# A change to a kernel

A Trainium2 kernel in raw Bass. Each change is traced through the code before it is run; then its result is given, and at the end why.

## The inputs

From the reference program:

~~~python
kernel_name = 'mk_seq_postln_d1_jaxref_r8_af33ec'
_drawn_inputs = setup_inputs
def setup_inputs(seed: int=0):
    np.random.seed(seed)
    _w = jnp.asarray
    def _L0_attn_setup():
        import jax, jax.numpy as jnp
        import numpy as np
        B, S, D = (4, 512, 128)
        key = jax.random.key(seed)
        ks = jax.random.split(key, 7)
        scale = 1.0 / np.sqrt(D)
        return {'x': jax.random.normal(ks[0], (B, S, D), dtype=jnp.float32), 'W_in': jax.random.normal(ks[1], (D, D), dtype=jnp.float32) * scale, 'W_select': jax.random.normal(ks[2], (D, D), dtype=jnp.float32) * scale, 'W_gate': jax.random.normal(ks[3], (D, D), dtype=jnp.float32) * scale, 'W_out': jax.random.normal(ks[4], (D, D), dtype=jnp.float32) * scale, 'W_delta': jax.random.normal(ks[5], (D, D), dtype=jnp.float32) * scale, 'log_a': jax.random.normal(ks[6], (D,), dtype=jnp.float32) * 0.1}
    _L0_attn_in = _L0_attn_setup()
    def _L0_ffn_setup():
        import jax, jax.numpy as jnp
        import numpy as np
        TOPK = 8
        BN_EPS = 1e-05
        key = jax.random.key(seed)
        ks = jax.random.split(key, 5)
        b, n, d = (2, 128, 128)
        h, nk, kd = (8, 32, 128)
        ne = nk * nk
        scale = 0.02
        return {'inputs': jax.random.normal(ks[0], (b, n, d), jnp.float32), 'gamma': jnp.ones((d,), jnp.float32), 'beta': jnp.zeros((d,), jnp.float32), 'w_q': jax.random.normal(ks[1], (2 * h * kd, d), jnp.float32) * scale, 'keys': jax.random.normal(ks[2], (h, nk, 2, kd), jnp.float32) * scale, 'key_in': jax.random.normal(ks[3], (ne, d), jnp.float32) * scale, 'key_out': jax.random.normal(ks[4], (ne, d), jnp.float32) * scale}
    _L0_ffn_in = _L0_ffn_setup()
    _d = {'L0_attn_x': _L0_attn_in['x'], 'L0_attn_W_in': _L0_attn_in['W_in'], 'L0_attn_W_select': _L0_attn_in['W_select'], 'L0_attn_W_gate': _L0_attn_in['W_gate'], 'L0_attn_W_out': _L0_attn_in['W_out'], 'L0_attn_W_delta': _L0_attn_in['W_delta'], 'L0_attn_log_a': _L0_attn_in['log_a'], 'L0_ffn_gamma': _L0_ffn_in['gamma'], 'L0_ffn_beta': _L0_ffn_in['beta'], 'L0_ffn_w_q': _L0_ffn_in['w_q'], 'L0_ffn_keys': _L0_ffn_in['keys'], 'L0_ffn_key_in': _L0_ffn_in['key_in'], 'L0_ffn_key_out': _L0_ffn_in['key_out']}
    _x0 = _d['L0_attn_x']
    _d['L0_attn_x'] = jax.random.normal(jax.random.fold_in(jax.random.key(seed), 1), (4, 1024, 128), dtype=_x0.dtype)
    del _x0
    return _d
def setup_inputs(seed=0):
    import zlib
    import numpy as np
    out = dict(_drawn_inputs(seed))
    spreads = {'L0_ffn_gamma': (1.0, 0.6), 'L0_ffn_beta': (0.0, 0.8)}
    factors = {'L0_attn_log_a': 7.388,
     'L0_ffn_w_q': 8.0,
     'L0_ffn_keys': 8.0,
     'L0_ffn_key_in': 8.0,
     'L0_ffn_key_out': 8.0}
    for name, (base, spread) in spreads.items():
        noise = np.random.default_rng([zlib.crc32(name.encode()), seed]).standard_normal(out[name].shape)
        drawn = base * np.exp(spread * noise) if base else spread * noise
        out[name] = jnp.asarray(drawn.astype(out[name].dtype))
    for name, factor in factors.items():
        out[name] = (out[name] * factor).astype(out[name].dtype)
    return out
~~~

## The kernel

This version passes the check below. Parts that the changes do not touch are left out, as marked.

~~~python
from contextlib import ExitStack
import concourse.bass as bass
from concourse import mybir
ALU = mybir.AluOpType
ACT = mybir.ActivationFunctionType
AX_X = mybir.AxisListType.X
F32 = mybir.dt.float32
F16 = mybir.dt.float16
U16 = mybir.dt.uint16
U32 = mybir.dt.uint32
I32 = mybir.dt.int32
P = 128
LN_EPS = 1e-5
BN_EPS = 1e-5
W_SCALE = 2.0 ** 14
RANK = 4096.0
CODE_BASE = 128
EXP_CAP = 40.0
LAG = 2
def seqffn_kernel(nc, x, w_in, w_select, w_gate, w_out, w_delta, log_a, gamma, beta, w_q, keys,
                  key_in, key_out, out):
    B, S, D = x.shape
    H, NK, _, KD = keys.shape
    NE = NK * NK
    TOPK = 8
    T = B * S // P
    CH = 4
    CW = CH * P
    NCH = T // CH
    RING = 4
    ROW_CH = S // CW
    ROWS = 2 * H
    RH = 2 * H
    NCAND = 20
    SL = H * TOPK
    NS = T // 2
    SW = 2 * P
    NI, NJ = 64, 16
    GL = 6
    GELU_STEP = (0,) + tuple(range(1, NS - 2, 2))
    JR = NJ // 2
# ... lines 42 to 44 left out
    with ExitStack() as ctx:
        def sb(name, shape, dt=F32):
            return ctx.enter_context(nc.sbuf_tensor(name, shape, dt))
        def sem(name):
            return ctx.enter_context(nc.semaphore(name))
        psum = ctx.enter_context(nc.psum_tensor("psum", [P, 8 * 512], F32))
        def bank(i):
            return psum[:, i * 512:(i + 1) * 512]
# ... lines 53 to 62 left out
        ko = sb("ko", [P, NJ, P])
# ... lines 64 to 66 left out
        WIDE = NCH * CW
# ... lines 68 to 74 left out
        nmr1 = sb("nmr1", [P, T])
        x1 = sb("x1", [P, T, P])
        x1T = sb("x1T", [P, T * P])
        bst = sb("bst", [P, NCH, 6])
# ... lines 79 to 96 left out
        exk = sb("exk", [P, RH, TOPK])
        zsum = sb("zsum", [P, RH])
        zinv = sb("zinv", [P, RH])
        wk = sb("wk", [P, RH, TOPK])
        codes = sb("codes", [P, 2, 2 * SL], U16)
        lists = sb("lists", [P, 4, 2 * SL], F16)
        listsT = sb("listsT", [P, 2, 4, P // 2], F16)
        XW, YW = P * NI // 2, P * NJ // 2
        hots = arena[:, 0:XW + 3 * YW].bitcast(F16)
        hotx = hots[:, 0:2 * XW].rearrange("p (g i s) -> p g i s", i=NI, s=2)
        hoty = hots[:, 2 * XW:2 * XW + 2 * YW].rearrange("p (g j s) -> p g j s", j=NJ, s=2)
        hotw = hots[:, 2 * XW + 2 * YW:].rearrange("p (w g j s) -> p w g j s", w=2, j=NJ, s=2)
        AW = NJ * P
        at_pn = XW + 3 * YW
        pn = arena[:, at_pn:at_pn + 3 * AW].rearrange("p (u j w) -> p u j w", u=3, j=NJ)
        at_gl = at_pn + 3 * AW
        gl = arena[:, at_gl:at_gl + GL * AW].rearrange("p (u j w) -> p u j w", u=GL, j=NJ)
        zf = nat[:, 0:CH, :]
        st2 = sb("st2", [P, CH, 6])
        mv2 = sb("mv2", [P, CH, 2])
# ... lines 117 to 129 left out
        b_w, b_m = (bank(7), bank(6), bank(3), bank(4), bank(5)), bank(1)
        b_x1T = tuple(bank(i) for i in (0, 1, 2, 3))
        b_sim, b_p, b_g = (bank(0), bank(1)), 2, (bank(4), bank(5))
        b_lists = bank(7)[:, 0:256].bitcast(F16)
        y2 = psum[:, 6 * 512:8 * 512].rearrange("p (e w) -> p e w", e=2)[:, :, 256:512].rearrange(
            "p e (m d) -> p e m d", m=2)
        y_last = psum[:, 4 * 512:6 * 512].rearrange("p (e w) -> p e w", e=2)[:, :, 0:P]
        names = """iota_done ld_w ld_wout ld_keys ld_experts ld_rest ld_x0 ld_x1 ld_x2 ld_x3 ld_x4 ld_x5 ld_x6 ld_x7 c_ident c_iota
            c_misc w_trn w_evac m_mm m_evac c_cols c_nega
            xT_mm xT_evac z_delta z_out zc_done e_done ln_done sp_done z_in z_sel z_gate decay_done
            sel_tanh tin_done sel_done gate_done upd_done scan_done gated y1_mm x1_sum st1_done mv1_done sd1
            rstd1_done nmr1_done             nrm nrm_act nrm_pool x1T_mm x1T_evac bst_done bmv_done bsd_done bsd_inv bsc_half bsc_mu bsc_done
            xn_done sim_mm sims_ready vals_done idx_done ixf_done cand_done top_done dif_done ex_done
            lo_done code_done dt_done sgn_done hi_done hi_copied picked_done exk_done codes_done z_done zinv_done
            wk_done whi_done wlo_done conv_done lists_mm lists_evac hoty_done hot_done
            p_mm p_evac g_mm gelu_done a_done a_tail y2_mm zf_done st2_done mv2_done sd2 rstd2_done nmr2_done
            out_done stored""".split()
        s = {n: sem(n) for n in names}
        def p_base(m, hf):
            return 0 if m * 2 + hf in (2 * NS - 3, 2 * NS - 1) else b_p
        W_GROUPS = ((0, 4), (4, 5), (5, 9), (9, 13), (13, 17))
        block = ctx.enter_context(nc.Block())
        def wait(eng, name, value):
            if value <= 0:
                return
            eng.wait_ge(s[name], value)
        def by_parity(cols):
            return cols.rearrange("d (m p e) -> d m e p", p=P, e=2)
        @block.sync
        def _(sp_eng):
            for c in range(NCH):
                sp_eng.dma_start(x1[:, c * CH:(c + 1) * CH, :].rearrange("p (m e) d -> p m e d", e=2),
                                 x_v[:, 2 * c:2 * c + 2]).then_inc(s[f"ld_x{c}"], 16)
                if c == 0:
                    for n, w in enumerate((w_delta, w_in, w_select, w_gate)):
                        sp_eng.dma_start(nat[:, n, :], w).then_inc(s["ld_w"], 16)
            for g in range(2):
                sp_eng.dma_start(nat[:, 5 + 2 * g:7 + 2 * g, :],
                                 keys[4 * g:4 * g + 4].rearrange("h k p d -> (h k) p d")).then_inc(s["ld_keys"], 16)
            sp_eng.dma_start(wq[:, :, :], w_q.rearrange("(r k) d -> k r d", k=P)).then_inc(s["ld_keys"], 16)
            for b in range(2):
                half = slice(64 * b, 64 * b + 64)
                sp_eng.dma_start(nat[half, 9:17, :],
                                 key_in.rearrange("(i c b) d -> b i c d", c=JR, b=2)[b]).then_inc(s["ld_experts"], 16)
                sp_eng.dma_start(ko[half, :, :],
                                 key_out.rearrange("(i j) d -> i j d", j=NJ)).then_inc(s["ld_experts"], 16)
            out_q = outb.rearrange("p (m e) d -> p m e d", e=2)
            for q in range(NCH - 1):
                wait(sp_eng, "out_done", q + 1)
                sp_eng.dma_start(out_v[:, 2 * q:2 * q + 2], out_q).then_inc(s["stored"], 16)
            for u in range(2):
                sp_eng.wait_ge(s["out_done"], NCH + u)
                sp_eng.dma_start(out_v[:, NS - 2 + u], out_q[:, u]).then_inc(s["stored"], 16)
            sp_eng.wait_ge(s["stored"], 16 * (NCH + 1))
        @block.gpsimd
        def _(pool):
# ... lines 186 to 192 left out
            pool.iota(iota_i[:, 0:NI], pattern=[[NJ, NI], [0, 2]], base=0, channel_multiplier=0)
            pool.iota(iota_i[:, NI:], pattern=[[1, NJ], [0, 2]], base=0, channel_multiplier=0).then_inc(s["c_iota"], 1)
            def update(c):
                k = c % RING
                wait(pool, "sel_done", c + 1)
                wait(pool, "tin_done", c + 1)
                pool.tensor_tensor(tin[:, k], sel[:, k], tin[:, k], ALU.mult).then_inc(s["upd_done"], 1)
# ... lines 200 to 202 left out
            for c in (6, 7):
# ... lines 204 to 206 left out
                end.then_inc(s["nrm_pool"], 1)
            def candidate_sums(m):
                wait(pool, "vals_done", m * 2 + 2)
                wait(pool, "top_done", m)
                wait(pool, "dt_done", m)
                vx, vy = vals[:, 0], vals[:, 1]
                pool.tensor_tensor(cand[:, :, 0:8], vx[:, :, 0:1].to_broadcast([P, RH, 8]), vy, ALU.add)
                pool.tensor_tensor(cand[:, :, 8:12], vx[:, :, 1:2].to_broadcast([P, RH, 4]), vy[:, :, 0:4], ALU.add)
                pool.tensor_tensor(cand[:, :, 12:16].rearrange("p h (a b) -> p h a b", a=2),
                                   vx[:, :, 2:4].unsqueeze(3).to_broadcast([P, RH, 2, 2]),
                                   vy[:, :, 0:2].unsqueeze(2).to_broadcast([P, RH, 2, 2]), ALU.add)
                pool.tensor_tensor(cand[:, :, 16:20], vx[:, :, 4:8], vy[:, :, 0:1].to_broadcast([P, RH, 4]),
                                   ALU.add).then_inc(s["cand_done"], 1)
                wait(pool, "cand_done", m + 1)
                wait(pool, "ex_done", m)
                pool.tensor_tensor(dif[:, :, :], cand[:, :, :], cand[:, :, 0:1].to_broadcast([P, RH, NCAND]),
                                   ALU.subtract).then_inc(s["dif_done"], 1)
            def candidate_codes(m):
                wait(pool, "idx_done", m * 2 + 2)
                pool.tensor_copy(iyf[:, :, :], idx[:, 1])
                pool.tensor_scalar(ixf[:, :, :], idx[:, 0], float(CODE_BASE), float(NK), ALU.add, ALU.mult).then_inc(
                    s["ixf_done"], 1)
                wait(pool, "ixf_done", m + 1)
                wait(pool, "hi_done", m)
                iy = iyf[:, :, :]
                pool.tensor_tensor(code[:, :, 0:8], ixf[:, :, 0:1].to_broadcast([P, RH, 8]), iy, ALU.add)
                pool.tensor_tensor(code[:, :, 8:12], ixf[:, :, 1:2].to_broadcast([P, RH, 4]), iy[:, :, 0:4], ALU.add)
                pool.tensor_tensor(code[:, :, 12:16].rearrange("p h (a b) -> p h a b", a=2),
                                   ixf[:, :, 2:4].unsqueeze(3).to_broadcast([P, RH, 2, 2]),
                                   iy[:, :, 0:2].unsqueeze(2).to_broadcast([P, RH, 2, 2]), ALU.add)
                pool.tensor_tensor(code[:, :, 16:20], ixf[:, :, 4:8], iy[:, :, 0:1].to_broadcast([P, RH, 4]),
                                   ALU.add).then_inc(s["code_done"], 1)
            def over_eighth(m):
                wait(pool, "top_done", m + 1)
                wait(pool, "sgn_done", m)
                pool.tensor_tensor(above[:, :, :], cand[:, :, :], top[:, :, 7:8].to_broadcast([P, RH, NCAND]),
                                   ALU.subtract).then_inc(s["dt_done"], 1)
            def halves(m):
                wait(pool, "lists_mm", m)
                wait(pool, "wk_done", m + 1)
                flat = wk[:, :, :].rearrange("p h k -> p (h k)")
                pool.tensor_copy(lists[:, 2, :], flat).then_inc(s["whi_done"], 1)
                wait(pool, "whi_done", m + 1)
                pool.tensor_tensor(lists[:, 3, :], flat, lists[:, 2, :], ALU.subtract).then_inc(s["wlo_done"], 1)
            def weigh(m, hf):
                wait(pool, "p_evac", m * 2 + hf + 1)
                wait(pool, "gelu_done", (m // 2 + 1) * JR)
                at = slice(32 * hf, 32 * hf + 32)
                values = gl[:, m % GL].rearrange("p j (t g) -> p j t g", t=2)[:, :, :, at]
                p = pn[:, m % 3].rearrange("p j (t g) -> p j t g", t=2)[:, :, :, at]
                for r in range(2):
                    js = slice(JR * r, JR * r + JR)
                    pool.tensor_tensor(values[:, js], p[:, js], values[:, js], ALU.mult).then_inc(s["a_done"], 1)
            for m in range(NS + 2):
                if m >= 2:
                    halves(m - 2)
                if m >= 4:
                    weigh(m - 4, 1)
                if m < NS:
                    candidate_sums(m)
                if m >= 3:
                    weigh(m - 3, 0)
                if m < NS:
                    candidate_codes(m)
                    over_eighth(m)
            weigh(NS - 2, 1)
        @block.scalar
        def _(act):
            act.dma_start(cols[:, 0:1], log_a.rearrange("(d o) -> d o", o=1)).then_inc(s["ld_rest"], 16)
            act.dma_start(cols[:, 1:2], gamma.rearrange("(d o) -> d o", o=1)).then_inc(s["ld_rest"], 16)
            act.dma_start(cols[:, 2:3], beta.rearrange("(d o) -> d o", o=1)).then_inc(s["ld_rest"], 16)
            act.dma_start(nat[:, 4, :], w_out).then_inc(s["ld_wout"], 16)
            def weights_out(g):
                lo, hi = W_GROUPS[g]
                act.wait_ge(s["w_trn"], g + 1)
                act.activation(trn[:, lo:hi, :], b_w[g][:, 0:(hi - lo) * P], ACT.Copy,
                               scale=0.25 if g == 1 else 1.0).then_inc(s["w_evac"], 1)
            act.wait_ge(s["ld_rest"], 48)
            act.activation(a_base[:, :], cols[:, 0:1], ACT.Sigmoid).then_inc(s["c_cols"], 1)
# ... lines 286 to 326 left out
            def norm_here(c):
                act.wait_ge(s["nmr1_done"], 1)
                for n in range(c * CH, (c + 1) * CH):
                    end = act.activation(x1[:, n, :], x1[:, n, :], ACT.Identity, bias=nmr1[:, n:n + 1],
                                         scale=rstd1[:, n:n + 1])
                end.then_inc(s["nrm_act"], 1)
# ... lines 333 to 341 left out
            def normed(m):
                wait(act, "sim_mm", m * 2)
                act.activation(xn[:, :, :].rearrange("d t (g e) -> d t g e", e=2),
                               x1T[:, m * SW:(m + 1) * SW].rearrange("d (e t g) -> d t g e", e=2, t=2),
                               ACT.Identity, bias=bsc[:, 1:2], scale=bsc[:, 0:1]).then_inc(s["xn_done"], 1)
            def sims_out(m):
                for t in range(2):
                    wait(act, "sim_mm", m * 2 + (t + 1))
                    wait(act, "idx_done", m * 2 - 3 + t)
                    act.activation(sims[:, m % 2, t].rearrange("p r k -> p (r k)"), b_sim[t], ACT.Copy).then_inc(
                        s["sims_ready"], 1)
            def exps(m):
                wait(act, "dif_done", m + 1)
                wait(act, "lo_done", m)
                act.activation(ex[:, :], dif[:, :, :].rearrange("p h c -> p (h c)"), ACT.Exp).then_inc(s["ex_done"], 1)
            def low_halves(m):
                wait(act, "ex_done", m + 1)
                wait(act, "picked_done", m)
                act.activation(words16[:, :, :, 0], ex16, ACT.Copy).then_inc(s["lo_done"], 1)
            def high_copied(m):
                wait(act, "hi_done", m + 1)
                wait(act, "picked_done", m)
                act.activation(words16[:, 1, :, 1], words16[:, 0, :, 1], ACT.Copy).then_inc(s["hi_copied"], 1)
            def signs(m):
                wait(act, "dt_done", m + 1)
                wait(act, "hi_done", m)
                act.activation(sgn[:, :], above[:, :, :].rearrange("p h c -> p (h c)"), ACT.Sign).then_inc(s["sgn_done"], 1)
            def convert(m):
                wait(act, "codes_done", m + 1)
                wait(act, "lists_mm", m)
                act.activation(lists[:, 0:2, :], codes[:, :, :], ACT.Copy).then_inc(s["conv_done"], 1)
            def lists_out(m):
                wait(act, "lists_mm", m + 1)
                wait(act, "hot_done", m * 2)
                act.activation(listsT[:, :, :, :].rearrange("p h f t -> p f h t"),
                               b_lists.rearrange("p (f h t) -> p f h t", f=4, h=2), ACT.Copy).then_inc(s["lists_evac"], 1)
            def p_out(m, hf):
                wait(act, "p_mm", m * 2 + hf + 1)
                if hf == 0:
                    wait(act, "a_done", (m - 2) * 4)
                src = psum[:, p_base(m, hf) * 512:(p_base(m, hf) + 2) * 512].rearrange("p (t g j) -> p j t g", t=2, j=NJ)
                dst = pn[:, m % 3].rearrange("p j (t g) -> p j t g", t=2)[:, :, :, 32 * hf:32 * hf + 32]
                act.activation(dst, src, ACT.Copy, scale=1.0 / W_SCALE).then_inc(s["p_evac"], 1)
            def gelus(q):
                wait(act, "y2_mm", q * 2 - 4)
                for r in range(JR):
                    if r == 2:
                        signs(GELU_STEP[q])
                    wait(act, "g_mm", q * JR + (r + 1))
                    act.activation(gl[:, (2 * q) % GL:(2 * q) % GL + 2, 2 * r:2 * r + 2, :].rearrange("p m j w -> p j m w"),
                                   b_g[r % 2].rearrange("p (j m w) -> p j m w", j=2, m=2), ACT.Gelu).then_inc(
                                       s["gelu_done"], 1)
            def spread2(q):
                wait(act, "mv2_done", q + 1)
                wait(act, "nmr2_done", q)
                wait(act, "out_done", q)
                act.activation(rstd2[:, :], mv2[:, :, 1], ACT.Sqrt, bias=eps[:, 0:1]).then_inc(s["sd2"], 1)
            def norm_out(q):
                wait(act, "nmr2_done", q + 1)
                wait(act, "stored", q * 16)
                for t in range(CH):
                    end = act.activation(outb[:, t, :], zf[:, t, :], ACT.Identity, bias=nmr2[:, t:t + 1],
                                         scale=rstd2[:, t:t + 1])
                end.then_inc(s["out_done"], 1)
            def spread2_half(u):
                n = slice(2 * u, 2 * u + 2)
                act.wait_ge(s["mv2_done"], NCH + u)
                act.wait_ge(s["out_done"], NCH - 1)
                act.activation(rstd2[:, n], mv2[:, n, 1], ACT.Sqrt, bias=eps[:, 0:1]).then_inc(s["sd2"], 1)
            def norm_out_half(u):
                act.wait_ge(s["nmr2_done"], NCH + u)
                act.wait_ge(s["stored"], 16 * (NCH - 1))
                for t in range(2 * u, 2 * u + 2):
                    end = act.activation(outb[:, t, :], zf[:, t, :], ACT.Identity, bias=nmr2[:, t:t + 1],
                                         scale=rstd2[:, t:t + 1])
                end.then_inc(s["out_done"], 1)
            normed(0)
            sims_out(0)
            normed(1)
            for m in range(NS + 2):
                if m >= 3:
                    p_out(m - 3, 0)
                if m >= 2:
                    lists_out(m - 2)
                if m < NS:
                    exps(m)
                if m + 1 < NS:
                    sims_out(m + 1)
                if m + 2 < NS:
                    normed(m + 2)
                if 1 <= m <= NS:
                    high_copied(m - 1)
                if m >= 3:
                    p_out(m - 3, 1)
                if m < NS:
                    low_halves(m)
                if 1 <= m <= NS:
                    convert(m - 1)
                if m in GELU_STEP:
                    gelus(GELU_STEP.index(m))
                elif m < NS:
                    signs(m)
                if 5 <= m < NS and m % 2:
                    spread2(m // 2 - 2)
                if 6 <= m <= NS and m % 2 == 0:
                    norm_out(m // 2 - 3)
            spread2(NCH - 2)
            p_out(NS - 1, 0)
            p_out(NS - 1, 1)
            norm_out(NCH - 2)
            for u in range(2):
                spread2_half(u)
                norm_out_half(u)
        @block.vector
        def _(dve):
            dve.wait_ge(s["c_iota"], 1)
            dve.tensor_copy(iota[:, :, :], iota_i[:, :, :]).then_inc(s["iota_done"], 1)
            def evac_x(c):
                wait(dve, "xT_mm", c + 1)
                dve.tensor_copy(by_parity(xT[:, c]), b_xT[c % 2].rearrange("d (m e p) -> d m e p", m=2, e=2)).then_inc(
                    s["xT_evac"], 1)
            def capped(c):
                wait(dve, "z_out", c + 1)
                dve.tensor_scalar(ln1[:, c], zd[:, c], EXP_CAP, None, ALU.min).then_inc(s["zc_done"], 1)
            def softplus(c):
                wait(dve, "ln_done", c + 1)
                dve.scalar_tensor_tensor(out=zd[:, c], in0=ln1[:, c], scalar=1e-4, in1=zd[:, c], op0=ALU.max,
                                         op1=ALU.max).then_inc(s["sp_done"], 1)
# ... lines 470 to 477 left out
            def gate_out(c):
                k = c % RING
                wait(dve, "gate_done", c + 1)
                wait(dve, "scan_done", c + 1)
                wait(dve, "y1_mm", c + 1 - RING)
                dve.scalar_tensor_tensor(out=outg[:, k], in0=gate[:, k], scalar=1.0, in1=states[:, k], op0=ALU.add,
                                         op1=ALU.mult).then_inc(s["gated"], 1)
            def add_y(c):
# ... lines 486 to 489 left out
                for t in range(CH):
                    dve.bn_stats(st1[:, c * CH + t, :], x1[:, c * CH + t, :]).then_inc(s["st1_done"], 1)
            for c in range(NCH + 1):
                if c < NCH:
# ... lines 494 to 505 left out
            dve.tensor_tensor(mv1[:, :, 0], st1[:, :, 1], st1[:, :, 4], ALU.add).then_inc(s["mv1_done"], 1)
            dve.tensor_tensor(mv1[:, :, 1], st1[:, :, 1], st1[:, :, 4], ALU.subtract).then_inc(s["mv1_done"], 1)
            dve.tensor_tensor(rstd1[:, :], st1[:, :, 2], st1[:, :, 5], ALU.add).then_inc(s["mv1_done"], 1)
            dve.wait_ge(s["mv1_done"], 3)
# ... lines 510 to 520 left out
            def norm_x1(c):
                for n in range(c * CH, (c + 1) * CH):
                    end = dve.tensor_scalar(x1[:, n, :], x1[:, n, :], mv1[:, n:n + 1, 0], rstd1[:, n:n + 1],
                                            ALU.subtract, ALU.mult)
                end.then_inc(s["nrm"], 1)
            def batch_stats(c):
                wait(dve, "x1T_evac", c + 1)
                dve.bn_stats(bst[:, c, :], b_x1T[c % RING]).then_inc(s["bst_done"], 1)
# ... lines 529 to 545 left out
            dve.wait_ge(s["bsc_mu"], 1)
            dve.tensor_tensor(bsc[:, 1:2], cols[:, 2:3], bsd[:, :], ALU.subtract).then_inc(s["bsc_done"], 1)
            def greatest(m):
                for t in range(2):
                    wait(dve, "sims_ready", m * 2 + (t + 1))
                    wait(dve, "idx_done", m * 2 - 1 + t)
                    for r in range(ROWS):
                        p, h = r // H, r % H
                        end = dve.max(vals[:, p, t * H + h, :], sims[:, m % 2, t, r, :])
                    end.then_inc(s["vals_done"], 1)
            def indices(m):
                wait(dve, "code_done", m)
                for t in range(2):
                    wait(dve, "vals_done", m * 2 + (t + 1))
                    for r in range(ROWS):
                        p, h = r // H, r % H
                        end = dve.max_index(idx[:, p, t * H + h, :], vals[:, p, t * H + h, :], sims[:, m % 2, t, r, :])
                    end.then_inc(s["idx_done"], 1)
            def top_sums(m):
                wait(dve, "dt_done", m)
                wait(dve, "cand_done", m + 1)
                for r in range(RH):
                    end = dve.max(top[:, r, :], cand[:, r, :])
                end.then_inc(s["top_done"], 1)
            def pack(m):
                wait(dve, "code_done", m + 1)
                wait(dve, "sgn_done", m + 1)
                wait(dve, "picked_done", m)
                dve.scalar_tensor_tensor(
                    out=words16[:, 0, :, 1], in0=sgn[:, :], scalar=RANK,
                    in1=code[:, :, :].rearrange("p h c -> p (h c)"),
                    op0=ALU.mult, op1=ALU.add).then_inc(s["hi_done"], 1)
            def pick(m):
                wait(dve, "lo_done", m + 1)
                wait(dve, "hi_done", m + 1)
                for w in range(2):
                    if w == 1:
                        wait(dve, "hi_copied", m + 1)
                    for r in range(RH):
                        end = dve.max(picked[:, w, r, :], words[:, w, r, :])
                end.then_inc(s["picked_done"], 1)
            def weights_and_codes(m):
                wait(dve, "conv_done", m)
                wait(dve, "picked_done", m + 1)
                dve.tensor_copy(exk16, picked16[:, :, :, 0]).then_inc(s["exk_done"], 1)
                dve.tensor_scalar(codes[:, 0, :], picked16[:, 0, :, 1], NE - NJ, None, ALU.bitwise_and)
                wait(dve, "exk_done", m + 1)
                dve.reduce_sum(zsum[:, :], exk[:, :, :], AX_X).then_inc(s["z_done"], 1)
                dve.tensor_scalar(codes[:, 1, :], picked16[:, 0, :, 1], NJ - 1, None,
                                  ALU.bitwise_and).then_inc(s["codes_done"], 1)
                wait(dve, "z_done", m + 1)
                dve.reciprocal(zinv[:, :], zsum[:, :]).then_inc(s["zinv_done"], 1)
                wait(dve, "zinv_done", m + 1)
                wait(dve, "wlo_done", m)
                dve.scalar_tensor_tensor(out=wk[:, :, :], in0=exk[:, :, :], scalar=W_SCALE,
                                         in1=zinv[:, :].unsqueeze(2).to_broadcast([P, RH, TOPK]), op0=ALU.mult,
                                         op1=ALU.mult).then_inc(s["wk_done"], 1)
            def hots_of(m, hf):
                at = slice(32 * hf, 32 * hf + 32)
                def spread(f, n):
                    v = listsT[:, hf, f, :].rearrange("p (g s) -> p g s", s=2)
                    return v.unsqueeze(2).to_broadcast([P, 32, n, 2])
                wait(dve, "lists_evac", m + 1)
                dve.tensor_tensor(hoty[:, at], iota[:, NI:].unsqueeze(1).to_broadcast([P, 32, NJ, 2]),
                                  spread(1, NJ), ALU.is_equal).then_inc(s["hoty_done"], 1)
                wait(dve, "p_mm", m * 2 - 1 + hf)
                dve.tensor_tensor(hotx[:, at], iota[:, 0:NI].unsqueeze(1).to_broadcast([P, 32, NI, 2]),
                                  spread(0, NI), ALU.is_equal)
                wait(dve, "hoty_done", m * 2 + hf + 1)
                both = listsT[:, hf, 2:4, :].rearrange("p w (g s) -> p (w g) s", s=2).unsqueeze(2)
                dve.tensor_tensor(hotw[:, :, at].rearrange("p w g j s -> p w (g j s)"),
                                  hoty[:, at].rearrange("p g j s -> p (g j s)").unsqueeze(1).to_broadcast(
                                      [P, 2, 32 * NJ * 2]),
                                  both.to_broadcast([P, 64, NJ, 2]), ALU.mult).then_inc(s["hot_done"], 1)
            def residual(q):
                wait(dve, "out_done", q)
                wait(dve, "y2_mm", q * 2 + 2)
                dve.tensor_tensor(zf.rearrange("p (m e) d -> p m e d", e=2), y2.rearrange("p e m d -> p m e d"),
                                  x1[:, q * CH:(q + 1) * CH, :].rearrange("p (m e) d -> p m e d", e=2),
                                  ALU.add).then_inc(s["zf_done"], 1)
                wait(dve, "zf_done", q + 1)
                for t in range(CH):
                    end = dve.bn_stats(st2[:, t, :], zf[:, t, :])
                end.then_inc(s["st2_done"], 1)
                wait(dve, "st2_done", q + 1)
                for t in range(CH):
                    end = dve.bn_aggr(mv2[:, t, :], st2[:, t, :])
                end.then_inc(s["mv2_done"], 1)
            def scales(q):
                wait(dve, "sd2", q + 1)
                dve.reciprocal(rstd2[:, :], rstd2[:, :]).then_inc(s["rstd2_done"], 1)
                wait(dve, "rstd2_done", q + 1)
                dve.scalar_tensor_tensor(out=nmr2[:, :], in0=mv2[:, :, 0], scalar=-1.0, in1=rstd2[:, :],
                                         op0=ALU.mult, op1=ALU.mult).then_inc(s["nmr2_done"], 1)
            for m in range(NS + 2):
                if m < NS:
                    greatest(m)
                    indices(m)
                    top_sums(m)
                if 1 <= m <= NS:
                    pack(m - 1)
                    pick(m - 1)
                    weights_and_codes(m - 1)
                if m >= 2:
                    hots_of(m - 2, 0)
                    if 5 <= m < NS and m % 2:
                        residual(m // 2 - 2)
                    if 6 <= m <= NS and m % 2 == 0:
                        scales(m // 2 - 3)
                    hots_of(m - 2, 1)
            def last_residual(u):
                n = slice(2 * u, 2 * u + 2)
                dve.wait_ge(s["out_done"], NCH - 1)
                dve.wait_ge(s["y2_mm"], NS - 1 + u)
                dve.tensor_tensor(zf[:, n, :], y2[:, :, 0] if u == 0 else y_last, x1[:, T - 4 + 2 * u:T - 2 + 2 * u, :],
                                  ALU.add).then_inc(s["zf_done"], 1)
                dve.wait_ge(s["zf_done"], NCH + u)
                for t in range(2 * u, 2 * u + 2):
                    end = dve.bn_stats(st2[:, t, :], zf[:, t, :])
                end.then_inc(s["st2_done"], 1)
                dve.wait_ge(s["st2_done"], NCH + u)
                for t in range(2 * u, 2 * u + 2):
                    end = dve.bn_aggr(mv2[:, t, :], st2[:, t, :])
                end.then_inc(s["mv2_done"], 1)
# ... lines 670 to 676 left out
            residual(NCH - 2)
            dve.wait_ge(s["gelu_done"], NCH * JR)
            for hf in range(2):
                if hf == 1:
                    scales(NCH - 2)
                dve.wait_ge(s["p_evac"], (NS - 1) * 2 + hf + 1)
                at = slice(32 * hf, 32 * hf + 32)
                a = gl[:, (NS - 1) % GL].rearrange("p j (t g) -> p j t g", t=2)[:, :, :, at]
                dve.tensor_tensor(a, pn[:, (NS - 1) % 3].rearrange("p j (t g) -> p j t g", t=2)[:, :, :, at], a,
                                  ALU.mult).then_inc(s["a_tail"], 1)
# ... lines 687 to 690 left out
        def _(pe):
            def weights(g):
                lo, hi = W_GROUPS[g]
                for n in range(lo, hi):
                    end = pe.transpose(b_w[g][:, (n - lo) * P:(n - lo + 1) * P], nat[:, n, :], ident[:, :])
                end.then_inc(s["w_trn"], 1)
            def turn_x(c):
                wait(pe, f"ld_x{c}", 16)
                wait(pe, "xT_evac", c - 1)
                for t in range(CH):
                    end = pe.transpose(b_xT[c % 2][:, t * P:(t + 1) * P], x1[:, c * CH + t, :], ident[:, :])
                end.then_inc(s["xT_mm"], 1)
            def project_delta(c):
                wait(pe, "xT_evac", c + 1)
                wait(pe, "z_out", c - 1)
                pe.matmul(b_delta[c % 2], trn[:, 0, :], xT[:, c], start=True, stop=True).then_inc(s["z_delta"], 1)
            def project(c, which=(2, 1, 3)):
                for n in which:
                    to, done, used = {2: (b_sel, "z_sel", "sel_tanh"), 1: (b_in, "z_in", "tin_done"),
                                      3: (b_gate, "z_gate", "gate_done")}[n]
                    wait(pe, used, c if n == 3 else c - 1)
                    pe.matmul(to[c % 2], trn[:, n, :], xT[:, c], start=True, stop=True).then_inc(s[done], 1)
            def project_out(c):
# ... lines 714 to 755 left out
            for c in range(NCH):
                if c in (1, 3):
                    wait(pe, "nrm_act", c // 2 + 1)
                elif c in (6, 7):
                    wait(pe, "nrm_pool", c - 5)
                else:
                    wait(pe, "nrm", (1, 0, 2, 0, 3, 4)[c])
                wait(pe, "bst_done", c + 1 - RING)
                for t in range(CH):
                    end = pe.transpose(b_x1T[c % RING][:, t * P:(t + 1) * P], x1[:, c * CH + t, :], ident[:, :])
                end.then_inc(s["x1T_mm"], 1)
            pe.wait_ge(s["x1T_evac"], NCH)
            def scores(m):
                wait(pe, "xn_done", m + 1)
                for t in range(2):
                    wait(pe, "sims_ready", m * 2 - 1 + t)
                    pe.matmul(b_sim[t], xn[:, t], msim[:, :], start=True, stop=True).then_inc(s["sim_mm"], 1)
            def lists_turned(m):
                wait(pe, "conv_done", m + 1)
                wait(pe, "wlo_done", m + 1)
                wait(pe, "lists_evac", m)
                wait(pe, "zf_done", m // 2 - 1)
                for f in range(4):
                    end = pe.transpose(b_lists[:, f * P:(f + 1) * P], lists[:, f, :], ident16[:, :])
                end.then_inc(s["lists_mm"], 1)
            def scatter(m, hf):
                if p_base(m, hf) != b_p:
                    pe.wait_ge(s["sims_ready"], 2 * NS)
                wait(pe, "p_evac", m * 2 + hf - (1 if m * 2 + hf > 2 * NS - 4 else 0))
                wait(pe, "hot_done", m * 2 + (hf + 1))
                for k in range(32):
                    g = 32 * hf + k
                    for e in range(2):
                        for tile in range(2):
                            rows = slice(64 * tile, 64 * tile + 64)
                            at = (p_base(m, hf) + tile) * 512 + NJ * k
                            for part in range(2):
                                end = pe.matmul(psum[64 * e:64 * e + 64, at:at + NJ], hotx[rows, g, :, e],
                                                hotw[rows, part, g, :, e], start=(part == 0), stop=(part == 1))
                end.then_inc(s["p_mm"], 1)
            def experts_in(q):
                tokens = x1T[:, q * CW:(q + 1) * CW].rearrange("d (m e p) -> d e m p", m=2, e=2)
                for r in range(JR):
                    wait(pe, "gelu_done", q * JR + r - 1)
                    for b in range(2):
                        for e in range(2):
                            end = pe.matmul(b_g[r % 2][64 * e:64 * e + 64, b * SW:(b + 1) * SW],
                                            trn[:, 9 + r, 64 * b:64 * b + 64], tokens[:, e], start=True, stop=True)
                    end.then_inc(s["g_mm"], 1)
            def experts_out(m):
                wait(pe, "zf_done", m // 2)
                for j in range(NJ):
                    if m < NS - 1:
                        wait(pe, "a_done", m * 4 + 3 + j // JR)
                    else:
                        pe.wait_ge(s["a_tail"], 2)
                    for e in range(2):
                        rows = slice(64 * e, 64 * e + 64)
                        end = pe.matmul(y2[:, e, m % 2] if m < NS - 1 else y_last[:, e], gl[rows, m % GL, j, :], ko[rows, j, :], start=(j == 0),
                                        stop=(j == NJ - 1))
                end.then_inc(s["y2_mm"], 1)
            scores(0)
            for m in range(NS + 2):
                if m >= 2:
                    lists_turned(m - 2)
                if m + 1 < NS:
                    scores(m + 1)
                if m >= 3:
                    scatter(m - 3, 1)
                if m >= 4:
                    wait(pe, "lists_evac", m - 1)
                    experts_out(m - 4)
                if m in GELU_STEP:
                    experts_in(GELU_STEP.index(m))
                if m >= 2:
                    scatter(m - 2, 0)
            scatter(NS - 1, 1)
            experts_out(NS - 2)
            experts_out(NS - 1)
_INS = ['L0_attn_x', 'L0_attn_W_in', 'L0_attn_W_select', 'L0_attn_W_gate', 'L0_attn_W_out', 'L0_attn_W_delta',
        'L0_attn_log_a', 'L0_ffn_gamma', 'L0_ffn_beta', 'L0_ffn_w_q', 'L0_ffn_keys', 'L0_ffn_key_in',
        'L0_ffn_key_out']
def kernel(**inputs):
    import numpy as _np
# ... lines 840 to 844 left out
    for name in _INS:
        a = _np.ascontiguousarray(inputs[name])
        arrays[f"in_{name}_dram"] = a
        args.append(nc.dram_tensor(f"in_{name}_dram", a.shape, _mybir.dt.from_np(a.dtype), kind="ExternalInput").ap())
    shape = inputs['L0_attn_x'].shape
    args.append(nc.dram_tensor("out_0_dram", shape, _mybir.dt.float32, kind="ExternalOutput").ap())
    seqffn_kernel(nc, *args)
    r = _run(nc, [arrays], core_ids=[0])
    return r.results[0]["out_0_dram"]
~~~

## The check

Each version is built for the chip and then run in the instruction-level simulator with its race detector on. The run must end, and the outputs must be finite and agree with the reference within bounds. A version can fail by a data race, a semaphore race, a deadlock, NaN or inf, wrong values, a read of memory that it has not written, or a refusal by the build. The simulator fills memory that was never written with NaN and refuses most reads of bytes that still belong to an earlier tile.

## Change 1, to the kernel above

~~~diff
--- before.py
+++ after.py
@@ -100,7 +100,7 @@
         wk = sb("wk", [P, RH, TOPK])
         codes = sb("codes", [P, 2, 2 * SL], U16)
         lists = sb("lists", [P, 4, 2 * SL], F16)
-        listsT = sb("listsT", [P, 2, 4, P // 2], F16)
+        listsT = sb("listsT", [P, 2, 2, 4, P // 2], F16)
         XW, YW = P * NI // 2, P * NJ // 2
         hots = arena[:, 0:XW + 3 * YW].bitcast(F16)
         hotx = hots[:, 0:2 * XW].rearrange("p (g i s) -> p g i s", i=NI, s=2)
@@ -133,7 +133,8 @@
         b_lists = bank(7)[:, 0:256].bitcast(F16)
         y2 = psum[:, 6 * 512:8 * 512].rearrange("p (e w) -> p e w", e=2)[:, :, 256:512].rearrange(
             "p e (m d) -> p e m d", m=2)
-        y_last = psum[:, 4 * 512:6 * 512].rearrange("p (e w) -> p e w", e=2)[:, :, 0:P]
+        y_other = psum[:, 4 * 512:6 * 512].rearrange("p (e w) -> p e w", e=2)[:, :, 256:512].rearrange(
+            "p e (m d) -> p e m d", m=2)
         names = """iota_done ld_w ld_wout ld_keys ld_experts ld_rest ld_x0 ld_x1 ld_x2 ld_x3 ld_x4 ld_x5 ld_x6 ld_x7 c_ident c_iota
             c_misc w_trn w_evac m_mm m_evac c_cols c_nega
             xT_mm xT_evac z_delta z_out zc_done e_done ln_done sp_done z_in z_sel z_gate decay_done
@@ -146,7 +147,9 @@
             out_done stored""".split()
         s = {n: sem(n) for n in names}
         def p_base(m, hf):
-            return 0 if m * 2 + hf in (2 * NS - 3, 2 * NS - 1) else b_p
+            return 0 if m * 2 + hf in (2 * NS - 5, 2 * NS - 3, 2 * NS - 1) else b_p
+        def y_base(m):
+            return y_other if m in (NS - 4, NS - 3, NS - 1) else y2
         W_GROUPS = ((0, 4), (4, 5), (5, 9), (9, 13), (13, 17))
         block = ctx.enter_context(nc.Block())
         def wait(eng, name, value):
@@ -257,19 +260,25 @@
                 for r in range(2):
                     js = slice(JR * r, JR * r + JR)
                     pool.tensor_tensor(values[:, js], p[:, js], values[:, js], ALU.mult).then_inc(s["a_done"], 1)
-            for m in range(NS + 2):
+            for m in range(NS):
+                wait(pool, "hot_done", 2 * (m - 2))
                 if m >= 2:
                     halves(m - 2)
                 if m >= 4:
                     weigh(m - 4, 1)
-                if m < NS:
-                    candidate_sums(m)
+                candidate_sums(m)
                 if m >= 3:
                     weigh(m - 3, 0)
-                if m < NS:
-                    candidate_codes(m)
-                    over_eighth(m)
-            weigh(NS - 2, 1)
+                if m == NS - 1:
+                    weigh(NS - 4, 1)
+                candidate_codes(m)
+                over_eighth(m)
+            pool.wait_ge(s["hot_done"], 2 * NS - 3)
+            for hf in range(2):
+                weigh(NS - 3, hf)
+            pool.wait_ge(s["hot_done"], 2 * NS)
+            for hf in range(2):
+                weigh(NS - 2, hf)
         @block.scalar
         def _(act):
             act.dma_start(cols[:, 0:1], log_a.rearrange("(d o) -> d o", o=1)).then_inc(s["ld_rest"], 16)
@@ -372,8 +381,8 @@
                 act.activation(lists[:, 0:2, :], codes[:, :, :], ACT.Copy).then_inc(s["conv_done"], 1)
             def lists_out(m):
                 wait(act, "lists_mm", m + 1)
-                wait(act, "hot_done", m * 2)
-                act.activation(listsT[:, :, :, :].rearrange("p h f t -> p f h t"),
+                wait(act, "hot_done", m * 2 - 2)
+                act.activation(listsT[:, m % 2].rearrange("p h f t -> p f h t"),
                                b_lists.rearrange("p (f h t) -> p f h t", f=4, h=2), ACT.Copy).then_inc(s["lists_evac"], 1)
             def p_out(m, hf):
                 wait(act, "p_mm", m * 2 + hf + 1)
@@ -418,35 +427,45 @@
             normed(0)
             sims_out(0)
             normed(1)
-            for m in range(NS + 2):
+            for m in range(NS):
                 if m >= 3:
                     p_out(m - 3, 0)
                 if m >= 2:
                     lists_out(m - 2)
-                if m < NS:
-                    exps(m)
+                exps(m)
+                if m == NS - 1:
+                    p_out(m - 3, 1)
+                if m >= 1:
+                    high_copied(m - 1)
+                if 3 <= m < NS - 1:
+                    p_out(m - 3, 1)
+                low_halves(m)
                 if m + 1 < NS:
                     sims_out(m + 1)
                 if m + 2 < NS:
                     normed(m + 2)
-                if 1 <= m <= NS:
-                    high_copied(m - 1)
-                if m >= 3:
-                    p_out(m - 3, 1)
-                if m < NS:
-                    low_halves(m)
-                if 1 <= m <= NS:
+                if m >= 1:
                     convert(m - 1)
+                if m == NS - 1:
+                    lists_out(NS - 2)
                 if m in GELU_STEP:
                     gelus(GELU_STEP.index(m))
-                elif m < NS:
+                else:
                     signs(m)
-                if 5 <= m < NS and m % 2:
+                if m >= 5 and m % 2:
                     spread2(m // 2 - 2)
-                if 6 <= m <= NS and m % 2 == 0:
+                if m >= 6 and m % 2 == 0:
                     norm_out(m // 2 - 3)
+            p_out(NS - 3, 0)
+            high_copied(NS - 1)
+            p_out(NS - 3, 1)
+            convert(NS - 1)
+            lists_out(NS - 1)
+            p_out(NS - 2, 0)
+            norm_out(NCH - 3)
+            p_out(NS - 2, 1)
+            p_out(NS - 1, 0)
             spread2(NCH - 2)
-            p_out(NS - 1, 0)
             p_out(NS - 1, 1)
             norm_out(NCH - 2)
             for u in range(2):
@@ -603,7 +622,7 @@
             def hots_of(m, hf):
                 at = slice(32 * hf, 32 * hf + 32)
                 def spread(f, n):
-                    v = listsT[:, hf, f, :].rearrange("p (g s) -> p g s", s=2)
+                    v = listsT[:, m % 2, hf, f, :].rearrange("p (g s) -> p g s", s=2)
                     return v.unsqueeze(2).to_broadcast([P, 32, n, 2])
                 wait(dve, "lists_evac", m + 1)
                 dve.tensor_tensor(hoty[:, at], iota[:, NI:].unsqueeze(1).to_broadcast([P, 32, NJ, 2]),
@@ -612,7 +631,7 @@
                 dve.tensor_tensor(hotx[:, at], iota[:, 0:NI].unsqueeze(1).to_broadcast([P, 32, NI, 2]),
                                   spread(0, NI), ALU.is_equal)
                 wait(dve, "hoty_done", m * 2 + hf + 1)
-                both = listsT[:, hf, 2:4, :].rearrange("p w (g s) -> p (w g) s", s=2).unsqueeze(2)
+                both = listsT[:, m % 2, hf, 2:4, :].rearrange("p w (g s) -> p (w g) s", s=2).unsqueeze(2)
                 dve.tensor_tensor(hotw[:, :, at].rearrange("p w g j s -> p w (g j s)"),
                                   hoty[:, at].rearrange("p g j s -> p (g j s)").unsqueeze(1).to_broadcast(
                                       [P, 2, 32 * NJ * 2]),
@@ -620,7 +639,10 @@
             def residual(q):
                 wait(dve, "out_done", q)
                 wait(dve, "y2_mm", q * 2 + 2)
-                dve.tensor_tensor(zf.rearrange("p (m e) d -> p m e d", e=2), y2.rearrange("p e m d -> p m e d"),
+                if q == NCH - 3:
+                    dve.wait_ge(s["lists_evac"], NS - 1)
+                dve.tensor_tensor(zf.rearrange("p (m e) d -> p m e d", e=2),
+                                  y_base(2 * q).rearrange("p e m d -> p m e d"),
                                   x1[:, q * CH:(q + 1) * CH, :].rearrange("p (m e) d -> p m e d", e=2),
                                   ALU.add).then_inc(s["zf_done"], 1)
                 wait(dve, "zf_done", q + 1)
@@ -637,27 +659,44 @@
                 wait(dve, "rstd2_done", q + 1)
                 dve.scalar_tensor_tensor(out=nmr2[:, :], in0=mv2[:, :, 0], scalar=-1.0, in1=rstd2[:, :],
                                          op0=ALU.mult, op1=ALU.mult).then_inc(s["nmr2_done"], 1)
-            for m in range(NS + 2):
-                if m < NS:
-                    greatest(m)
-                    indices(m)
-                    top_sums(m)
-                if 1 <= m <= NS:
+            def halves_here(m):
+                dve.wait_ge(s["lists_mm"], m)
+                dve.wait_ge(s["wk_done"], m + 1)
+                flat = wk[:, :, :].rearrange("p h k -> p (h k)")
+                dve.tensor_copy(lists[:, 2, :], flat).then_inc(s["whi_done"], 1)
+                dve.wait_ge(s["whi_done"], m + 1)
+                dve.tensor_tensor(lists[:, 3, :], flat, lists[:, 2, :], ALU.subtract).then_inc(s["wlo_done"], 1)
+            for m in range(NS):
+                greatest(m)
+                indices(m)
+                top_sums(m)
+                if m >= 1:
                     pack(m - 1)
                     pick(m - 1)
                     weights_and_codes(m - 1)
+                if m == NS - 1:
+                    halves_here(NS - 2)
                 if m >= 2:
                     hots_of(m - 2, 0)
-                    if 5 <= m < NS and m % 2:
+                    if m >= 5 and m % 2:
                         residual(m // 2 - 2)
-                    if 6 <= m <= NS and m % 2 == 0:
+                    if m >= 6 and m % 2 == 0:
                         scales(m // 2 - 3)
                     hots_of(m - 2, 1)
+            hots_of(NS - 2, 0)
+            pack(NS - 1)
+            pick(NS - 1)
+            weights_and_codes(NS - 1)
+            halves_here(NS - 1)
+            hots_of(NS - 2, 1)
+            scales(NCH - 3)
+            for hf in range(2):
+                hots_of(NS - 1, hf)
             def last_residual(u):
                 n = slice(2 * u, 2 * u + 2)
                 dve.wait_ge(s["out_done"], NCH - 1)
                 dve.wait_ge(s["y2_mm"], NS - 1 + u)
-                dve.tensor_tensor(zf[:, n, :], y2[:, :, 0] if u == 0 else y_last, x1[:, T - 4 + 2 * u:T - 2 + 2 * u, :],
+                dve.tensor_tensor(zf[:, n, :], y_base(NS - 2 + u)[:, :, u], x1[:, T - 4 + 2 * u:T - 2 + 2 * u, :],
                                   ALU.add).then_inc(s["zf_done"], 1)
                 dve.wait_ge(s["zf_done"], NCH + u)
                 for t in range(2 * u, 2 * u + 2):
@@ -781,7 +820,7 @@
             def scatter(m, hf):
                 if p_base(m, hf) != b_p:
                     pe.wait_ge(s["sims_ready"], 2 * NS)
-                wait(pe, "p_evac", m * 2 + hf - (1 if m * 2 + hf > 2 * NS - 4 else 0))
+                wait(pe, "p_evac", m * 2 + hf - (1 if m * 2 + hf > 2 * NS - 6 else 0))
                 wait(pe, "hot_done", m * 2 + (hf + 1))
                 for k in range(32):
                     g = 32 * hf + k
@@ -802,20 +841,24 @@
                             end = pe.matmul(b_g[r % 2][64 * e:64 * e + 64, b * SW:(b + 1) * SW],
                                             trn[:, 9 + r, 64 * b:64 * b + 64], tokens[:, e], start=True, stop=True)
                     end.then_inc(s["g_mm"], 1)
-            def experts_out(m):
-                wait(pe, "zf_done", m // 2)
-                for j in range(NJ):
+            def experts_out(m, first=0, last=NJ):
+                if first == 0:
+                    wait(pe, "zf_done", {NS - 4: 0, NS - 3: 0, NS - 1: NCH - 1}.get(m, m // 2 if m < NS - 4 else NCH - 2))
+                    if m == NS - 4:
+                        pe.wait_ge(s["gelu_done"], NCH * JR)
+                for j in range(first, last):
                     if m < NS - 1:
                         wait(pe, "a_done", m * 4 + 3 + j // JR)
                     else:
                         pe.wait_ge(s["a_tail"], 2)
                     for e in range(2):
                         rows = slice(64 * e, 64 * e + 64)
-                        end = pe.matmul(y2[:, e, m % 2] if m < NS - 1 else y_last[:, e], gl[rows, m % GL, j, :], ko[rows, j, :], start=(j == 0),
-                                        stop=(j == NJ - 1))
-                end.then_inc(s["y2_mm"], 1)
+                        end = pe.matmul(y_base(m)[:, e, m % 2], gl[rows, m % GL, j, :], ko[rows, j, :],
+                                        start=(j == 0), stop=(j == NJ - 1))
+                if last == NJ:
+                    end.then_inc(s["y2_mm"], 1)
             scores(0)
-            for m in range(NS + 2):
+            for m in range(NS):
                 if m >= 2:
                     lists_turned(m - 2)
                 if m + 1 < NS:
@@ -827,9 +870,20 @@
                     experts_out(m - 4)
                 if m in GELU_STEP:
                     experts_in(GELU_STEP.index(m))
+                if m == NS - 1:
+                    experts_out(NS - 4)
+                    lists_turned(NS - 2)
                 if m >= 2:
                     scatter(m - 2, 0)
+            scatter(NS - 3, 1)
+            scatter(NS - 2, 0)
+            lists_turned(NS - 1)
+            experts_out(NS - 3, 0, 10)
+            scatter(NS - 2, 1)
+            scatter(NS - 1, 0)
             scatter(NS - 1, 1)
+            experts_out(NS - 3, 10)
+            pe.wait_ge(s["lists_evac"], NS)
             experts_out(NS - 2)
             experts_out(NS - 1)
 _INS = ['L0_attn_x', 'L0_attn_W_in', 'L0_attn_W_select', 'L0_attn_W_gate', 'L0_attn_W_out', 'L0_attn_W_delta',
~~~

### Trace

1. Hunks in order, with T = 32, NS = 16, NCH = 8, JR = 8, GL = 6 and GELU_STEP = (0,1,3,…,13).
- `listsT` gains a parity axis, 1 KiB more per partition.
- `y_last` becomes `y_other`: banks 4 and 5, columns 256:512.
- `p_base` is 0 for m*2+hf in (27, 29, 31); `y_base` is `y_other` for m = 12, 13, 15.
- Pool loop ends at 15, gains a `hot_done` wait and a new tail; `halves(14)` and `halves(15)` leave Pool.
- `lists_out` writes by parity and waits `hot_done` ≥ 2m−2.
- ACT loop reordered, new tail.
- `hots_of` reads by parity.
- `residual` reads `y_base(2q)`; for q = 5 it waits `lists_evac` ≥ 15.
- DVE gains `halves_here` and a new tail; `last_residual` reads `y_base(14+u)[:, :, u]`.
- `scatter` relaxes its `p_evac` wait above index 26.
- `experts_out` is splittable, with new `zf_done` and `gelu_done` waits; new PE tail.

2. Pool counts. Trip m calls `weigh(m-4, 1)` for m ≥ 4 and `weigh(m-3, 0)` for m ≥ 3. Trip 14: weigh(10,1), weigh(11,0). Trip 15: weigh(11,1), weigh(12,0), then `weigh(NS - 4, 1)` = weigh(12,1). Tail: (13,0), (13,1), (14,0), (14,1). Each runs once, in order, 2 increments each, so `a_done` ends at 60. `experts_out(14)` needs 14·4+3+1 = 60. `halves` runs 0..13 on Pool and 14, 15 on DVE, 16 increments in all.

3. Do `whi_done` and `wlo_done` increments from two engines race? halves_here(14) follows `weights_and_codes(14)`, which holds `wait(dve, "wlo_done", m)` = 14, so Pool's last increment has landed first. `lists_mm` ≥ 14 protects `lists[:, 2:4]` from `lists_turned(13)`.

4. ACT coverage. `p_out` runs (12,0) and (12,1) in trip 15 and (13,0)…(15,1) in the tail, in index order. `lists_out` runs 0..13, then 14 in trip 15 and 15 in the tail. `norm_out` runs q = 0..4 in the loop, then 5 and 6. `spread2` runs 0..5, then 6. Parity: lists_out(m) overwrites what `hots_of(m-2, ·)` read, finished at `hot_done` = 2m−2, which is the new wait.

5. Does the reordered ACT loop deadlock in a middle trip? ACT order in trip m: exps(m), high_copied(m−1), p_out(m−3,1), low_halves(m), sims_out(m+1). exps(m) needs Pool's candidate_sums(m). Pool first waits `hot_done` ≥ 2m−4 (DVE trip m−1) and runs weigh(m−4,1), fed by ACT trip m−1, then needs `vals_done` from greatest(m), fed by sims_out(m) of trip m−1. high_copied(m−1) needs pack(m−1), whose signs and codes come from trip m−1. low_halves(m) needs pick(m−1), which needs `hi_copied`, issued ahead of it. p_out(m−3,1) needs scatter(m−3,1), behind scores(m+1), which needs normed(m+1) and `sims_ready` ≥ 2m+2, both from trip m−1. No cycle forms.

6. Trip 15, deadlock check. PE order: lists_turned(13), scatter(12,1), experts_out(11), experts_out(12), lists_turned(14), scatter(13,0).
- experts_out(12) needs `a_done` 52 from weigh(12,1), which needs `p_evac` 26 from p_out(12,1). That is issued just after exps(15), and candidate_sums(15) precedes both weighs on Pool.
- lists_turned(14) needs convert(14), `wlo_done` 15, `lists_evac` 14 and `zf_done` ≥ 14//2−1 = 6.
- `zf_done` = 6 is the increment of residual(5): residual(q) gives q+1, and residual(5) runs at DVE m = 15.
- residual(5) now holds `dve.wait_ge(s["lists_evac"], NS - 1)` = 15.
- `lists_evac` 15 is the increment of lists_out(14), which holds `wait(act, "lists_mm", m + 1)` = 15.
- `lists_mm` 15 is the increment of lists_turned(14).

This reads as a cycle: lists_turned(14) → zf_done 6 → residual(5) → lists_evac 15 → lists_out(14) → lists_mm 15 → lists_turned(14).

7. Is the `lists_turned` wait as step 6 took it? The line is `wait(pe, "zf_done", m // 2 - 1)`, and the diff has no hunk inside `lists_turned`: the hunk before `scatter` begins at `def scatter`. With m = 14, `m // 2 - 1` = 6. The constant is checked against the old code. There lists_turned(14) ran at PE step 16, residual(5) ran at DVE step 15 needing `y2_mm` ≥ 12 from experts_out(11) at step 15, and 6 was reachable. At a middle trip, lists_turned(4) at step 6 waits 1, given by residual(0) at step 5. The count is consistent: residual(m//2−2) must have read bank 7 before the transposes write `b_lists` there.

8. Can another increment bring `zf_done` to 6? The loop runs residual(q) for m = 5, 7, …, 15, so q = 0..5. Before trip 15 the value is 5. `NCH - 3` = 5, so the new wait sits in residual(5), ahead of the `tensor_tensor` that carries `then_inc(s["zf_done"], 1)`. The other increments are residual(6) and `last_residual`, later in the DVE stream. The Trainium skill, page "PSUM — Partial Sum Buffer", states that the VectorE queue is strict FIFO, so they cannot pass the blocked wait.

9. Can `lists_evac` reach 15 otherwise? Only `lists_out` increments it, once per call: lists_out(0..13) give 14. The fifteenth needs `lists_mm` 15, only `lists_turned` increments that, and calls 0..13 give 14. Both semaphores stay one short, and `zf_done` stays at 5. The cycle holds on every schedule.

10. Could an earlier fault come first?
- `y_other`, written by experts_out(12) in banks 4 and 5 (`b_g`): `pe.wait_ge(s["gelu_done"], NCH * JR)` = 64 orders it after the last Gelu read.
- `sims_out(m+1)`, now later, still waits `sim_mm` and `idx_done` ≥ 2m−1+t; the PE rewrite of `b_sim` waits `sims_ready`.
- lists_out(m) against experts_out writes into bank 7: `wait(pe, "lists_evac", m - 1)` precedes experts_out(m−4). The next lists_turned follows those matmuls on PE, and its evacuation waits `lists_mm`.
- scatter(12,1), index 25, waits `p_evac` 25 on banks 2 and 3. scatter(13,0), index 26, is not above 26 and waits 26, but it lies behind the cycle.
- Operands: `lists` (F16) and `wk` are SBUF and legal on DVE. `both` merges (w g) over a contiguous 2×64 block. `rearrange("p h f t -> p f h t")` keeps three free dims.

None of these fails ahead of trip 15.

11. The remaining tail, briefly. residual(6) reads `y_other` after `y2_mm` 14. experts_out(15) waits `zf_done` 7 before reusing banks 4 and 5, and experts_out(14) waits `zf_done` 6 and `lists_evac` 16. The p_base alternation 27→0, 28→2, 29→0 fits the relaxed wait. `last_scales` and the final DVE calls are left out and are not needed here.

12. Weighing. The three-way cycle among PE's lists_turned(14), DVE's residual(5) and ACT's lists_out(14) follows from printed lines alone and is certain on every schedule. No race, bad read or refusal was found that precedes it. The run should stop in trip 15 with `zf_done` at 5, `lists_mm` at 14 and `lists_evac` at 14, so a deadlock is the expected outcome.

Verdict before the run: it deadlocks (chance of passing: 2 in 100).

### Result

The version deadlocked.

~~~text
DeadlockException: Deadlock detected!
simulate(): machine quiescent with 25 timeline(s) still parked — deadlock:
  core 0 I-12500: parked on SemWait { wait: SyncWait { sync_type: semaphore, id: 197, ant_name: Some("zf_done"), wait_mode: sem_ge_imm, wait_value: Some(6), wait_reg: None }, receive_overhead_ns: 29 }
  core 0 I-1523: parked on SemWait { wait: SyncWait { sync_type: semaphore, id: 186, ant_name: Some("lists_mm"), wait_mode: sem_ge_imm, wait_value: Some(15), wait_reg: None }, receive_overhead_ns: 4 }
  core 0 I-4242: parked on SemWait { wait: SyncWait { sync_type: semaphore, id: 187, ant_name: Some("lists_evac"), wait_mode: sem_ge_imm, wait_value: Some(15), wait_reg: None }, receive_overhead_ns: 7 }
[cut]
~~~

## Trying a fix

Step 6 of the trace found this cycle. Each printed wait fits it: `zf_done` 6 on PE, `lists_mm` 15 on ACT and `lists_evac` 15 on DVE; the message is cut after these. `lists_turned(14)` should require only `residual(4)`, because `residual(5)` now follows `lists_out(14)`.

~~~diff
--- before.py
+++ after.py
@@ -814,5 +814,5 @@
                 wait(pe, "wlo_done", m + 1)
                 wait(pe, "lists_evac", m)
-                wait(pe, "zf_done", m // 2 - 1)
+                wait(pe, "zf_done", m // 2 - (2 if m == NS - 2 else 1))
                 for f in range(4):
                     end = pe.transpose(b_lists[:, f * P:(f + 1) * P], lists[:, f, :], ident16[:, :])
~~~

`lists_turned(14)` now waits for `zf_done` 5, given in trip 13, so `lists_out(14)` can release `residual(5)`. Bank 7 stays ordered: `residual(5)` reads after `lists_evac` 15, while `lists_turned(15)` and `experts_out(14)` still require `zf_done` 6. A start flag in bank 7 leaves the finished `y2` data in place. The tail counts close on paper. The remaining risk is a race or stall in the reordered tail or left-out lines, which outweighs any risk in the wait itself. Chance of passing: 87 in 100.

The patched version passed the check.

The run confirms that asking for `zf_done` 5 at `m == NS - 2` removes the cycle, and that the reordered tail has no second fault in the simulator; the patched version was not run on a chip. The patch cures the fault and keeps the early lists_turned(14). It gives up only the old order of residual(5) before those transposes. Dropping the `lists_evac` wait from `residual` is another place to mend, not tried.

## Why change 1 failed

The rule comes from the code: a wait cannot be met by an increment that lies behind it. In the original kernel the same `zf_done` line was harmless, because residual(5) had no `lists_evac` wait and could run before the transposes that waited for it.

A chip would hang too (not run): the Trainium skill, page "Debugging Trainium Hangs", lists unsatisfiable semaphore waits as a cause of hangs.

The trace in hindsight. The trace's verdict was right. Step 6 decided it by chaining lists_turned(14), residual(5) and lists_out(14); steps 8 and 9 excluded every other increment. The result agrees with step 10: no earlier fault was reported in that run. Step 11 passed over left-out DVE tail lines without resting on them. The trace named no second fault. The tail it checked briefly is unchanged in the patched version, which passed in the simulator.

To carry over. When a change adds a wait that reverses the order of two users of one piece of memory (here bank 7, with residual(5) after lists_out(14)), recompute the unchanged wait that enforced the old order at that trip. If both remain, they form a cycle.
